# A change to a kernel

A Trainium2 kernel in raw Bass. Each change is traced through the code before it is run; then its result is given, and at the end why.

## The inputs

The reference program's inputs, by name, type and shape:

~~~text
x: float32 [4, 512, 512]
ctx_1024: float32 [4, 512, 256]
L0_attn_w_atten: float32 [1536, 512]
L0_attn_w_proj: float32 [512, 512]
L0_xattn_Wq: float32 [128, 256]
L0_xattn_bq: float32 [128]
L0_xattn_Wk: float32 [128, 256]
L0_xattn_bk: float32 [128]
L0_ffn_W_router: float32 [512, 8]
L0_ffn_We_gate: float32 [8, 512, 352]
L0_ffn_We_up: float32 [8, 512, 352]
L0_ffn_We_down: float32 [8, 352, 512]
L0_ffn_Ws_gate: float32 [512, 704]
L0_ffn_Ws_up: float32 [512, 704]
L0_ffn_Ws_down: float32 [704, 512]
~~~

## The kernel

This version passes the check below. Parts that the changes do not touch are left out, as marked.

~~~python
from contextlib import ExitStack
import numpy as np
import concourse.bass as bass
from concourse import mybir
P = 128
F32 = mybir.dt.float32
F32R = mybir.dt.float32r
I32 = mybir.dt.int32
ALU = mybir.AluOpType
ACT = mybir.ActivationFunctionType
AX_X = mybir.AxisListType.X
BATCHES, TOKENS, DIM = 4, 512, 512
CTX = 256
HEADS, HDIM = 16, 32
EXPERTS, EDIM = 8, 352
SHARED = 2
SLOTS = EXPERTS + SHARED
TT = TOKENS // P
TILES = BATCHES * TT
CC = DIM // P
GROUPS = HEADS * HDIM // P
GH = P // HDIM
STEPS = GROUPS * TT
# ... lines 24 to 27 left out
SLOT_COLS = ROUTED_TILES + 2
GU_SIZE, D_SIZE = SLOTS * 2 * DIM * EDIM, SLOTS * EDIM * DIM
EXP_LAG, INVERT_LAG, TURN_LAG, WEIGH_LAG = 1, 2, 3, 4
HCHUNKS = [(f * P, min(P, EDIM - f * P)) for f in range((EDIM + P - 1) // P)]
NF = len(HCHUNKS)
# ... lines 33 to 35 left out
LOWEST = -3e38
PLACES = STEPS * GH
FFN_PLACE = BATCHES * PLACES + 4
QUERIES, KEYS = (-1, -1, 1, 1), (3, 5, 7, 7)
# ... lines 40 to 46 stand in the diff
SAME_VALUE_COPIES = (13, 16, 24, 26)
# ... lines 48 to 61 stand in the diff
    energy=(12, 13, 15, 16), energy_max=(12, 13, 15, 16), energy_exp=(14, 15, 16, 21), energy_divide=(15, 18, 21, 25),
    attention_turn=(32, 34, 34, 35), attention_copy=(33, 34, 35, 35),
    second_stats=(23, 31, 31, 32), second_variance=(33,), second_scale=(36, 37, 40, 41), second_turn=(40, 41, 42, 43),
# ... lines 65 to 71 stand in the diff
    project=((16, 16, 17, 17), (18, 18, 19, 19), (20, 20, 21, 21), (22, 22, 23, 23)), add_projected=(18, 20, 22, 24),
    second_stats=(19, 21, 23, 25), second_variance=(26,), attention_turn=(25, 26, 27, 27), attention_copy=(25, 26, 27, 28),
# ... lines 74 to 80 stand in the diff
            return stack.enter_context(nc.sbuf_tensor(name, shape, dt))
        def sem(name):
            return stack.enter_context(nc.semaphore(name))
        def under(name, shape, dt=F32):
            with ExitStack() as at:
                return at.enter_context(nc.sbuf_tensor(name, shape, dt))
        with ExitStack() as low:
            xnT_low = low.enter_context(nc.sbuf_tensor("xnT_low", [P, CC, TOKENS], F32R))
            wqk_high = [low.enter_context(nc.sbuf_tensor(f"wqk_high{g}", [P, CC, 2 * P], F32R)) for g in range(GROUPS)]
        acc = sb("acc", [P, TILES, DIM])
        ident = sb("ident", [P, P])
# ... lines 92 to 100 left out
        def sb(name, shape, dt=F32):
            return attention.enter_context(nc.sbuf_tensor(name, shape, dt))
# ... lines 103 to 108 left out
        assert (2 + CC + 4) * TOKENS >= 2 * CC * EDIM + NF * DIM
        def stack_slot(slot):
            return [sb(f"{name}{slot}", [3 * HDIM, GH, TOKENS], F32R) for name in ("qs", "ks")]
        def group_weights(g):
            raw = under(f"wqk{g}", [P, CC, 2 * P])
# ... lines 114 to 140 left out
        bias_sb = sb("bias_sb", [P, 2])
# ... lines 142 to 160 left out
        silu_unused = sb("silu_unused", [P, 1])
# ... lines 162 to 171 left out
        RES = (BATCHES - 1) * TT
        def weight_pieces():
            values = [tuple(w[:, c:c + 2, :] for w in (wv_sb, wv_high, wv_low)) for c in (0, 2)]
            groups = [(wqk[g][:], wqk_high[g][:], wqk_low[g][:]) for g in range(GROUPS)]
            return [groups[0]] + values + groups[1:]
# ... lines 177 to 187 left out
        def sb(name, shape, dt=F32):
            return stack.enter_context(nc.sbuf_tensor(name, shape, dt))
        gu_raw = sb("gu_raw", [P, 2 * CC, EDIM])
        d_raw = sb("d_raw", [P, NF, DIM])
        gu_hi, d_hi, gu_lo, d_lo = [], [], [], []
# ... lines 193 to 198 left out
        class Path:
            def __init__(self, name, xT_bank, buffers):
# ... lines 201 to 211 left out
                self.h_done = sem(name + "_h_done")
                self.hT_mm = sem(name + "_hT_mm")
# ... lines 214 to 216 left out
                self.y_out = sem(name + "_y_out")
        G_BANK, U_BANK, HT_BANK, Y_BANK, COUNT_BANK = 0, 1, 5, 3, 7
        shared = Path("shared", None, 2)
        sg = sb("sg", [P, EDIM])
        hidden = sb("hidden", [P, NF * P])
        h_hi = sb("h_hi", [P, NF, P], F32R)
        h_lo = sb("h_lo", [P, NF, P], F32R)
# ... lines 224 to 236 left out
        both = sb("both", [P, TILES, EXPERTS])
        tots = sb("tots", [P, TILES, EXPERTS])
        before = sb("before", [P, TILES + 1, EXPERTS])
# ... lines 240 to 252 left out
        ps = stack.enter_context(nc.psum_tensor("ps", [P, 8, 512], F32))
        S_BANK, T_BANK, O_BANK, QK_BANK, X_BANK = 0, 2, 4, 5, 6
        HALVES = (slice(0, TOKENS // 2), slice(TOKENS // 2, TOKENS))
# ... lines 256 to 265 left out
        def unit(G, i, half=0):
            return 2 * G + i + 2 if G else 2 * half + i
# ... lines 268 to 274 left out
                return X_BANK + t % 2
            return X_BANK if t % 2 == (b == 1) else QK_BANK
        def first_norm_places(b):
# ... lines 278 to 288 stand in the diff
        TABLE_PLACES = (36, 36, 37, 37, 38, 38, 39, 39)
        LAG, STORE_LAG = 2, 5
        def shared_step(place):
# ... lines 292 to 300 left out
        def group_start(G):
            b, g = divmod(G, GROUPS)
            return b * PLACES + (g - 1) * STEPS if g else (b - 1) * PLACES
        def units_at(place, early_at, first_at, at):
            return [(G, i) for G in range(1, ALL_GROUPS)
                    for i, when in enumerate(early_at[G] if G in early_at else at if G % GROUPS else first_at)
                    if group_start(G) + when == place]
        def chunks_at(place, start, at):
            return [c for c in range(CC) if max(0, start + at[c]) == place]
        def tiles_at(place, start, at):
            return [t for t, when in enumerate(at) if start + when == place]
        def cross_at(place):
            for p in range(BATCHES):
                since = place - (p + 1) * PLACES
# ... lines 315 to 322 left out
        w_high = sem("w_high")
        w_split = sem("w_split")
# ... lines 325 to 333 left out
        v_mm = sem("v_mm")
        v_done = sem("v_done")
        qk_mm = sem("qk_mm")
# ... lines 337 to 394 left out
        y_stored = sem("y_stored")
        y_all = sem("y_all")
        y_cleared = sem("y_cleared")
# ... lines 398 to 403 stand in the diff
        W_LOADS = 5
        STACK = 2 * 3 * 16
        ROUTER_LINKS = 20
        def weight_chunks(gu, d):
            return ([gu[:, i:i + 2, :] for i in range(0, 2 * CC, 2)] +
                    [d[:, 0:NF - 1, :], d[0:HCHUNKS[-1][1], NF - 1, :]])
# ... lines 410 to 416 left out
        out_v = out.rearrange("(t p) d -> p t d", p=P)
# ... lines 418 to 424 left out
        def _(sp):
            def stack_high(G, i, half=0, cols=slice(0, TOKENS), done=stacked):
                sp.wait_ge(rope_high, unit(G, i, half) + 1)
                for j in ((0, 1), (0, 2))[i]:
                    sp.dma_start(stacks[G % 2][i][j * HDIM:(j + 1) * HDIM, :, cols].bitcast(F32),
                                 rope_b[i][:, cols]).then_inc(done, 16)
            def stack_low(G, i, half=0, cols=slice(0, TOKENS), done=stacked):
                j = (2, 1)[i]
                sp.wait_ge(rope_done, unit(G, i, half) + 1)
                sp.dma_start(stacks[G % 2][i][j * HDIM:(j + 1) * HDIM, :, cols].bitcast(F32),
                             rope_a[i][:, cols]).then_inc(done, 16)
# ... lines 436 to 444 left out
            def load_residual(p):
# ... lines 446 to 448 left out
                sp.dma_start(acc[:, RES:RES + TT, :], x_v[p]).then_inc(residual_loaded, 16)
# ... lines 450 to 453 left out
            def store_mixed(p):
                sp.wait_ge(xm_added, p * TT + TT)
                sp.dma_start(mixed_v[:, p * TT:(p + 1) * TT, :], acc[:, RES:RES + TT, :]).then_inc(mixed_stored, 16)
# ... lines 457 to 465 left out
            def load_weights(s):
                if not isinstance(s, int) or s:
                    sp.wait_ge(lo_made, s * WC)
                f0, fn = HCHUNKS[-1]
# ... lines 470 to 472 left out
                sp.dma_start(d_raw[0:fn, NF - 1, :], d_v[bass.ds(s * EDIM + f0, fn), :]).then_inc(raw_loaded, 16)
# ... lines 474 to 503 left out
            for place in range(FFN_PLACE):
# ... lines 505 to 516 left out
                b, at = divmod(place, PLACES)
# ... lines 518 to 526 left out
                if place == LOAD_ACC:
                    sp.wait_ge(qk_mm, unit(ALL_GROUPS - 1, 1) + 1)
                    sp.wait_ge(v_mm, TILES)
                    sp.wait_ge(mixed_stored, 16 * (BATCHES - 2))
                    sp.dma_start(acc[:, 0:2 * TT, :], mixed_v[:, 0:2 * TT, :]).then_inc(acc_loaded, 16)
# ... lines 532 to 547 left out
            sp.dma_start(acc[:, 2 * TT:RES, :], mixed_v[:, 2 * TT:RES, :]).then_inc(acc_loaded, 16)
# ... lines 549 to 560 left out
            def store_tiles(e):
                lo, hi = block_range(sp, e)
                with sp.Fori(lo, hi) as j:
                    sp.wait_ge(routed.y_out, j + 2)
# ... lines 565 to 578 left out
            sp.nop().then_inc(y_all, 1)
            for j in range(TILES + 3, 2 * TILES + STORE_LAG):
                if j < 2 * TILES:
                    load_tokens(j)
# ... lines 583 to 592 stand in the diff
            nc.gpsimd.memset(ident[:], 0.0).then_inc(zeroed, 1)
            nc.gpsimd.memset(power[:], -0.5).then_inc(zeroed, 1)
            pool.wait_ge(zeroed, 3)
            nc.gpsimd.affine_select(out=ident[:], in_=ident[:], compare_op=ALU.not_equal, fill=1.0, base=0,
# ... lines 597 to 610 left out
            def times_sine(G, i, half=0, cols=slice(0, TOKENS)):
                low = rope_a[i][:, cols]
                pool.wait_ge(rope_raw, 2 * unit(G, i, half) + 1)
                nc.gpsimd.tensor_tensor(low, low, sin_sb[:, cols], ALU.mult).then_inc(rope_sine, 1)
            def low_of_sum(G, i, half=0, cols=slice(0, TOKENS)):
# ... lines 616 to 621 stand in the diff
                        root(norm2, p)
                    if since in when["third_variance"]:
                        root(norm3, p)
            first_root(0)
            first_root(1)
            pool.wait_ge(tables_loaded, 32)
            for half in range(2):
                times_sine(0, 0, half, HALVES[half])
                times_sine(0, 1, half, HALVES[half])
                low_of_sum(0, 0, half, HALVES[half])
                low_of_sum(0, 1, half, HALVES[half])
            for place in range(FFN_PLACE):
                for G, i in units_at(place, OWN_RAW, FIRST_ROPE_RAW, ROPE_RAW):
                    times_sine(G, i)
                for G, i in units_at(place, OWN_SUM, FIRST_ROPE_SUM, ROPE_SUM):
# ... lines 637 to 642 stand in the diff
            pool.wait_ge(r_link, BATCHES * ROUTER_LINKS)
            pool.wait_ge(xn3_stored, 16 * BATCHES)
            nc.gpsimd.iota(lanes[:], pattern=[[1, P]], base=0, channel_multiplier=0,
                           allow_small_or_imprecise_dtypes=True).then_inc(consts_b, 1)
# ... lines 647 to 696 left out
        def _(act):
            def copy_turned(norm, k, t, dst, bank):
                act.wait_ge(norm.turned, k * TT + t + 1)
                nc.scalar.copy(dst, ps[:, bank, :].rearrange("p (c n) -> p c n", c=CC)).then_inc(norm.copied, 1)
# ... lines 701 to 703 left out
            pieces = weight_pieces()
            def weight_high(k):
                raw, high, low = pieces[k]
                nc.scalar.copy(high, raw).then_inc(w_high, 1)
# ... lines 708 to 714 left out
            def copy_probsT(n, h):
# ... lines 716 to 719 left out
                nc.scalar.copy(probsT[n % 2][:, h, 0:w], ps[:, T_BANK + h % 2, 0:w]).then_inc(pT_done, 1)
# ... lines 721 to 727 left out
            def copy_values(b, t, bank):
                act.wait_ge(v_mm, b * TT + t + 1)
                if b == 2:
                    act.wait_ge(pv_mm, b * STEPS)
                nc.scalar.copy(value_tile(b, t), ps[:, bank, :].rearrange("p (g n) -> p g n", g=GROUPS)).then_inc(v_done, 1)
            def cross(place):
                for p, since, when in cross_at(place):
                    for i in tiles_at(since, 0, when["context_copy"]):
                        act.wait_ge(qk2_mm, 2 * p + 2)
                        nc.scalar.activation(ctx_sb[:, i, :], ps[:, X_BANK + 1 - i, :], ACT.Identity,
                                             bias=bias_sb[:, i:i + 1], scale=1.0).then_inc(qk2_done, 1)
                    for t in tiles_at(since, 0, when["energy_exp"]):
# ... lines 740 to 745 left out
                        nc.scalar.activation(xn[:, t, :], ps[:, X_BANK + t % 2, :], ACT.Exp, bias=a_nb[:, t:t + 1],
                                             scale=1.0, accum_out=a_sums[:, t:t + 1]).then_inc(e_exp, 1)
                    for t in tiles_at(since, 0, when["attention_copy"]):
                        act.wait_ge(aT_mm, p * TT + t + 1)
                        act.wait_ge(proj_mm, p * TT + TT)
                        nc.scalar.copy(attT[:, :, t * P:(t + 1) * P],
# ... lines 752 to 758 left out
                    for t in tiles_at(since, 0, when["third_copy"]):
                        copy_turned(norm3, p, t, xn_xT[:, t, :, :], X_BANK + t % 2)
                    if since in when["router_copy"]:
                        act.wait_ge(r_mm, p + 1)
# ... lines 763 to 769 stand in the diff
                src, dst = weight_chunks(gu_raw, d_raw)[i], weight_chunks(gu_hi[buf], d_hi[buf])[i]
                nc.scalar.copy(dst, src).then_inc(hi_made, 1)
            def attend(place):
# ... lines 773 to 784 left out
                for b in range(BATCHES):
                    for t in tiles_at(place, b * PLACES, value_places(b)[1]):
                        copy_values(b, t, QK_BANK if b else FIRST_VALUE_BANKS[t])
                for b in range(1, BATCHES):
                    for t in tiles_at(place, (b - 1) * PLACES, first_norm_places(b)["copy"]):
                        copy_first_turned(b, t)
                for k, at in enumerate(SPLIT_WEIGHTS):
                    if place == at:
                        weight_high(k)
                cross(place)
                if place in SPLIT_PLACES:
                    if place == SPLIT_PLACES[0]:
                        act.wait_ge(raw_loaded, RAW)
                        act.wait_ge(s_mm, (ALL_STEPS - TT) * GH)
                    high_part(0, 0, SPLIT_PLACES.index(place))
            def split(n, buf, parts):
                for i in parts:
                    high_part(n, buf, i)
            def turn(path, j):
# ... lines 804 to 810 left out
                nc.scalar.copy(path.xT_hi[buf][:], source.rearrange("p (c n) -> p c n", c=CC)).then_inc(path.xT_hi_done, 1)
            def silu(path, j):
                act.wait_ge(path.gu_mm, j + 1)
                nc.scalar.activation(sg[:], ps[:, G_BANK, 0:EDIM], ACT.Silu).then_inc(path.sg_done, 1)
            def hidden_high(path, j):
                act.wait_ge(path.hT_mm, j + 1)
                nc.scalar.copy(h_hi[:], ps[:, HT_BANK, 0:NF * P].rearrange("p (f n) -> p f n", f=NF))\
                    .then_inc(path.h_hi_done, 1)
            def put_routed(j):
                act.wait_ge(routed.y_mm, j + 1)
                act.wait_ge(y_stored, j * 16 + 16)
                nc.scalar.copy(y_sb[:], ps[:, Y_BANK, :]).then_inc(routed.y_out, 1)
            def stack_first_keys(half, done):
                cols = HALVES[half]
                act.wait_ge(rope_high, unit(0, 1, half) + 1)
                for j in (0, 2):
                    act.dma_start(stacks[0][1][j * HDIM:(j + 1) * HDIM, :, cols].bitcast(F32), rope_b[1][:, cols])\
                        .then_inc(done, 16)
                act.wait_ge(rope_done, unit(0, 1, half) + 1)
                act.dma_start(stacks[0][1][HDIM:2 * HDIM, :, cols].bitcast(F32), rope_a[1][:, cols]).then_inc(done, 16)
            for t in range(TT):
                copy_first_turned(0, t)
            for half, done in enumerate((stacked_first, stacked)):
# ... lines 834 to 836 left out
            turn(shared, 0)
            for place in range(SHARED_PLACES):
                for half in range(2):
                    attend(FFN_PLACE + 2 * place + half)
# ... lines 841 to 854 stand in the diff
                    high_part(1, 1, place - NEXT_SPLIT)
            hidden_high(shared, TILES - 1)
            act.wait_ge(slots_ready, 2)
            for e in range(EXPERTS):
                lo, hi = block_range(act, e)
# ... lines 860 to 868 stand in the diff
                if e == 0:
                    act.wait_ge(shared.y_mm, TILES)
                split(e + 2, e % 2, range(CC, WC))
                with act.Fori(lo + 1, hi) as j:
                    silu(routed, j)
                    turn(routed, j + 1)
                    put_routed(j - 1)
                    hidden_high(routed, j)
            for j in range(TILES, 2 * TILES):
                if j + 1 < 2 * TILES:
                    turn(shared, j + 1)
                silu(shared, j)
# ... lines 881 to 887 stand in the diff
            for _ in range(WARM):
                nc.tensor.matmul(ps[:, S_BANK, 0:P], mask[:, 0:P], mask[:, 0:P], start=True, stop=True)
            pe.wait_ge(consts, 3)
            def turn_tile(norm, k, t, bank):
                pe.wait_ge(norm.scaled, k * TT + t + 1)
                for c in range(CC):
                    part = xn_xT[:, t, c, :] if norm is norm1 else xn[:, t, c * P:(c + 1) * P]
                    last = nc.tensor.transpose(ps[:, bank, c * P:(c + 1) * P], part, ident[:])
                last.then_inc(norm.turned, 1)
            def turn_first(b, t):
                if t < 2:
                    if b == 1 or t == 1:
                        pe.wait_ge(rope_raw, 2 * unit(GROUPS * b - 1, t if b == 1 else 1) + 2)
# ... lines 901 to 922 left out
            def project_qk(G, i, chunks, bank, cols=slice(0, TOKENS)):
                b, g = divmod(G, GROUPS)
                if 0 in chunks and G:
                    if i:
                        before = (G - 1, 1) if bank == X_BANK else (0, 1) if bank == O_BANK else (G, 0)
                        pe.wait_ge(rope_raw, 2 * unit(*before) + 2)
                    elif g == 0:
                        pe.wait_ge(xnT_low_done, (b - 1) * TT + TT)
                    elif G == 1:
                        pe.wait_ge(rope_raw, 2 * unit(0, 0) + 2)
                    elif b == 2 and g == 1:
                        pe.wait_ge(rope_raw, 2 * unit(G - 1, 1) + 2)
                    else:
                        pe.wait_ge(v_done, b * TT + ((0, 2, 4) if b == 2 else (1, 3, 4))[g - 1])
                        if b == 0:
                            pe.wait_ge(rope_raw, 2 * unit(G - 1, 0) + 2)
                if 0 in chunks and b:
                    pe.wait_ge(w_split, WEIGHTS_SPLIT[g])
                at = slice(i * P, (i + 1) * P)
                high, low = wqk_high[g], wqk_low[g]
                products = ((high, xnT_high), (high, xnT_low), (low, xnT_high)) if b else ((wqk[g], xnT),)
                for c in chunks:
                    for k, (w, xT) in enumerate(products):
                        last = nc.tensor.matmul(ps[:, bank, cols], w[:, c, at], xT[:, c, cols],
                                                start=(c == 0 and k == 0), stop=(c == CC - 1 and k == len(products) - 1))
                if CC - 1 in chunks:
                    last.then_inc(qk_mm, 1)
            def values(b, t, chunks, bank=QK_BANK):
                if 0 in chunks:
# ... lines 952 to 954 left out
                    elif t == 0:
                        pe.wait_ge(rope_raw, 2 * unit(GROUPS * b + (b == 2), 1) + 2)
                        pe.wait_ge(w_split, 3)
                    elif b == 2 and t != 2:
                        pe.wait_ge(v_done, b * TT + t)
                    elif t == 1:
                        pe.wait_ge(rope_raw, 2 * unit(GROUPS * b + 1, 1) + 2)
                    elif t == 2 and b != 2:
                        pe.wait_ge(v_done, b * TT + 2)
                    else:
                        pe.wait_ge(rope_raw, 2 * unit(GROUPS * b + 2, 1) + 2)
# ... lines 966 to 970 left out
                if CC - 1 in chunks:
                    v.then_inc(v_mm, 1)
# ... lines 973 to 984 left out
            def turn_probs(n, h):
# ... lines 986 to 992 left out
                for j in range(n % TT + 1):
                    last = nc.tensor.transpose(ps[:, T_BANK + h % 2, j * P:(j + 1) * P],
                                               probs[n % TT][:, h, j * P:(j + 1) * P], ident[:])
                last.then_inc(pT_mm, 1)
# ... lines 997 to 1002 left out
            def weigh(n):
# ... lines 1004 to 1010 left out
                for j in range(i + 1):
                    v = value_tile(b, j)
                    for h in range(GH):
                        last = nc.tensor.matmul(ps[h * HDIM:(h + 1) * HDIM, O_BANK, i * P:(i + 1) * P],
# ... lines 1015 to 1017 left out
                last.then_inc(pv_mm, 1)
# ... lines 1019 to 1033 left out
            def project_context(p, i):
# ... lines 1035 to 1044 left out
                for c in range(NCTX):
                    last = nc.tensor.matmul(ps[:, X_BANK + 1 - i, :], w[:, c, :], ctx_sb[:, c, :],
                                            start=(c == 0), stop=(c == NCTX - 1))
                last.then_inc(qk2_mm, 1)
# ... lines 1049 to 1055 left out
            def turn_attention(p, t):
# ... lines 1057 to 1061 left out
                for c in range(TT):
                    last = nc.tensor.transpose(ps[:, X_BANK + t % 2, c * P:(c + 1) * P],
                                               xn[:, t, c * P:(c + 1) * P], ident[:])
                last.then_inc(aT_mm, 1)
            def mix(p, t, chunks):
# ... lines 1067 to 1076 left out
                for c in chunks:
                    last = nc.tensor.matmul(ps[:, X_BANK + t % 2, :], xn_xT[:, t, c, :], attT[:, c, :],
                                            start=(c == 0), stop=(c == TT - 1))
                if TT - 1 in chunks:
                    last.then_inc(xm_mm, 1)
            def router(p):
                pe.wait_ge(norm3.copied, p * TT + TT)
                for c in range(CC):
                    last = nc.tensor.matmul(ps[c * HDIM:(c + 1) * HDIM, X_BANK, :], wr_sb[:, c, :], xn_xT[:, :, c, :],
                                            start=True, stop=True, skip_group_check=True)
                last.then_inc(r_mm, 1)
            def turn_router(p):
                pe.wait_ge(r_copied, p + 1)
                for t in range(TT):
                    last = nc.tensor.transpose(ps[:, X_BANK, t * P:(t + 1) * P], logits_sb(p)[:, t * P:(t + 1) * P], ident[:])
                last.then_inc(r_turned, 1)
# ... lines 1093 to 1140 left out
                    for t in tiles_at(place, (b - 1) * PLACES, first_norm_places(b)["turn"]):
                        turn_first(b, t)
                cross(place)
            def turn(path, j):
                pe.wait_ge(path.x_loaded, j + 1)
                for c in range(CC):
                    last = nc.tensor.transpose(ps[:, path.xT_bank, c * P:(c + 1) * P], path.x[:, c * P:(c + 1) * P], ident[:])
                last.then_inc(path.x_turned, 1)
            def gate_up(path, j, buf, chunks=range(CC)):
# ... lines 1150 to 1152 left out
                high, low = path.xT_hi[k], path.xT_lo[k]
                for c in chunks:
                    for i, (xT, w) in enumerate(((high, gu_hi[buf]), (high, gu_lo[buf]), (low, gu_hi[buf]))):
                        for m, bank in enumerate((G_BANK, U_BANK)):
                            last = nc.tensor.matmul(ps[:, bank, 0:EDIM], xT[:, c, :], w[:, m * CC + c, :],
                                                    start=(c == 0 and i == 0), stop=(c == CC - 1 and i == 2))
                if chunks[-1] == CC - 1:
                    last.then_inc(path.gu_mm, 1)
            def down(path, j, buf):
                pe.wait_ge(path.hT_done, j + 1)
                for f, (f0, fn) in enumerate(HCHUNKS):
                    for i, (h, w) in enumerate(((h_hi, d_hi[buf]), (h_hi, d_lo[buf]), (h_lo, d_hi[buf]))):
                        last = nc.tensor.matmul(ps[:, Y_BANK, :], h[0:fn, f, :], w[0:fn, f, :],
                                                start=(f == 0 and i == 0), stop=(f == NF - 1 and i == 2))
                last.then_inc(path.y_mm, 1)
            def turn_hidden(path, j):
                pe.wait_ge(path.h_done, j + 1)
                for f in range(NF):
                    last = nc.tensor.transpose(ps[:, HT_BANK, f * P:(f + 1) * P], hidden[:, f * P:(f + 1) * P], ident[:])
                last.then_inc(path.hT_mm, 1)
# ... lines 1173 to 1186 left out
            for place in range(SHARED_PLACES):
# ... lines 1188 to 1196 left out
                for part in tiles_at(place, 0, TABLE_PLACES):
                    pe.wait_ge(columns_made, 1 + part * LANE_PART // TILES)
                    pe.wait_ge(lanes_made, part + 1)
                    for i in range(part * LANE_PART, (part + 1) * LANE_PART):
                        last = nc.tensor.matmul(ps[:, COUNT_BANK, 2 * P:2 * P + SLOT_COLS], in_lane[:, i, :],
                                                in_column[:, i, :], start=(i == 0), stop=(i == 2 * TILES - 1))
                    if part == len(TABLE_PLACES) - 1:
                        last.then_inc(table_mm, 1)
# ... lines 1205 to 1214 left out
                if j >= 0 and step == 2:
                    if j:
                        pe.wait_ge(shared.y_out, j)
                        down(shared, j - 1, 0)
                    turn_hidden(shared, j)
            pe.wait_ge(slots_ready, 2)
            for e in range(EXPERTS):
# ... lines 1222 to 1226 left out
                turn(routed, lo + 1)
                if e == 0:
                    pe.wait_ge(shared.y_out, TILES)
                    down(shared, TILES - 1, 0)
                else:
                    pe.wait_ge(routed.y_out, lo)
                    down(routed, lo - 1, e % 2)
                turn_hidden(routed, lo)
                if e == 0:
                    pe.wait_ge(shared.y_out, TILES + 1)
                with pe.Fori(lo + 1, hi) as j:
                    gate_up(routed, j, (e + 1) % 2)
                    turn(routed, j + 1)
                    pe.wait_ge(routed.y_out, j)
                    down(routed, j - 1, (e + 1) % 2)
                    turn_hidden(routed, j)
            pe.wait_ge(lo_made, SLOTS * WC)
            for j in range(TILES, 2 * TILES):
                gate_up(shared, j, 1)
                if j == TILES:
                    total = pe.value_load(first_i[0:1, EXPERTS:EXPERTS + 1], min_val=EXPERTS * LEAST, max_val=ROUTED_TILES)
                    pe.wait_ge(routed.y_out, total)
                    down(routed, total - 1, 0)
                else:
                    if j == TILES + 1:
                        pe.wait_ge(routed.y_out, total + 1)
                    pe.wait_ge(shared.y_out, j)
# ... lines 1254 to 1260 stand in the diff
            def tile_stats(norm, b, t):
                source = raw_x(t) if norm is norm1 else acc[:, RES + t, :]
                nc.vector.bn_stats(norm.stats[:, t, :], source).then_inc(norm.stats_made, 1)
            def variances(norm, k):
# ... lines 1265 to 1267 left out
                for t in range(TT):
                    nc.vector.bn_aggr(norm.mv[:, t, :], norm.stats[:, t, :]).then_inc(norm.stats_made, 1)
                dve.wait_ge(norm.stats_made, k * per + per)
                nc.vector.tensor_scalar(norm.veps[:], norm.mv[:, :, 1], EPS, None, ALU.add).then_inc(norm.var_made, 1)
            def scale(norm, k, b, t):
                if t == 0:
                    dve.wait_ge(norm.root_made, k + 1 + (norm is norm1 and k > 0))
# ... lines 1275 to 1289 stand in the diff
                if G:
                    dve.wait_ge(stacked_first, STACK)
                    dve.wait_ge(stacked, G * STACK)
                dve.wait_ge(qk_mm, unit(G, i, half) + 1)
                pass_wait(dve)
                nc.vector.stream_shuffle(low, raw, swap).then_inc(rope_raw, 1)
                nc.vector.tensor_tensor(high, raw, cos_sb[:, cols], ALU.mult).then_inc(rope_raw, 1)
            def rope_add(G, i, half=0, cols=slice(0, TOKENS)):
                low, high = rope_a[i][:, cols], rope_b[i][:, cols]
                dve.wait_ge(rope_sine, unit(G, i, half) + 1)
                dve.wait_ge(rope_raw, 2 * unit(G, i, half) + 2)
                nc.vector.tensor_tensor(low, low, high, ALU.add).then_inc(rope_sum, 1)
                dve.wait_ge(rope_sum, unit(G, i, half) + 1)
                nc.vector.tensor_copy(high.bitcast(F32R), low).then_inc(rope_high, 1)
            def mask_and_max(n, h):
# ... lines 1305 to 1309 left out
                nc.vector.tensor_tensor_reduce(probs[n % TT][:, h, 0:w], ps[:, S_BANK + h % 2, 0:w],
                                               mask[:, TOKENS - w:], 1.0, LOWEST, ALU.add, ALU.max,
# ... lines 1312 to 1335 left out
            def add_to_residual(p, t, ready, added):
# ... lines 1337 to 1339 left out
                at = acc[:, RES + t, :]
                nc.vector.tensor_tensor(at, at, ps[:, X_BANK + t % 2, :], ALU.add)\
                    .then_inc(added, 1)
            def first_norm(place):
                b = place // PLACES + 1
                if b < BATCHES:
                    start = (b - 1) * PLACES
                    for t in tiles_at(place, start, first_norm_places(b)["stats"]):
# ... lines 1348 to 1353 left out
                    for t in tiles_at(place, start, first_norm_places(b)["scale"]):
                        scale(norm1, b, b, t)
                    for t in tiles_at(place, start, first_norm_places(b)["low"]):
                        dve.wait_ge(norm1.copied, b * TT + t + 1)
                        cols = slice(t * P, (t + 1) * P)
                        nc.vector.tensor_tensor(xnT_low[:, :, cols], ps[:, first_bank(b, t), :].rearrange("p (c n) -> p c n", c=CC),
                                                xnT_high[:, :, cols].bitcast(F32), ALU.subtract).then_inc(xnT_low_done, 1)
# ... lines 1361 to 1370 left out
            def route(b, part):
# ... lines 1372 to 1379 left out
                if part == 0:
# ... lines 1381 to 1383 left out
                    nc.vector.tensor_tensor(r_t[:], r_lg[:], wide(r_m[:]), ALU.subtract).then_inc(r_shift, 1)
# ... lines 1385 to 1405 left out
            def cross(place):
                for p, since, when in cross_at(place):
# ... lines 1408 to 1435 left out
                    if since in when["route"]:
                        route(p, when["route"].index(since))
            def low_part(n, buf, i):
                dve.wait_ge(hi_made, n * WC + (i + 1))
                src, high, dst = (weight_chunks(gu, d)[i] for gu, d in
                                  ((gu_raw, d_raw), (gu_hi[buf], d_hi[buf]), (gu_lo[buf], d_lo[buf])))
                nc.vector.tensor_tensor(dst, src, high.bitcast(F32), ALU.subtract).then_inc(lo_made, 1)
            def first_stats(half):
# ... lines 1444 to 1450 left out
                for t in tiles:
                    nc.vector.bn_aggr(norm1.mv[:, t, :], norm1.stats[:, t, :]).then_inc(norm1.stats_made, 1)
                dve.wait_ge(norm1.stats_made, 4 * half + 4)
                at = slice(2 * half, 2 * half + 2)
                nc.vector.tensor_scalar(norm1.veps[:, at], norm1.mv[:, at, 1], EPS, None, ALU.add).then_inc(norm1.var_made, 1)
            def attend(place):
# ... lines 1457 to 1464 left out
                    normalise(n // TT)
                for G, i in units_at(place, OWN_RAW, FIRST_ROPE_RAW, ROPE_RAW):
                    rope_products(G, i, qk_bank(G, i))
# ... lines 1468 to 1475 stand in the diff
            for path in (shared, routed):
                dve.nop().then_inc(path.y_out, 1)
            dve.nop().then_inc(y_stored, 16)
# ... lines 1479 to 1484 left out
            def add_choices():
                dve.wait_ge(xn3_stored, 16 * BATCHES)
                nc.vector.tensor_tensor(both[:], onehot[:, 0], onehot[:, 1], ALU.add).then_inc(both_done, 1)
                link(nc.vector.memset(before[:, 0, :], 0.0))
                link(nc.vector.memset(first[:, 0:1], 0.0))
            def count_tokens():
# ... lines 1491 to 1495 left out
                for step in range(TILES.bit_length() - 1):
# ... lines 1497 to 1500 left out
                    link(nc.vector.tensor_tensor(dst[:, by:, :], src[:, by:, :], src[:, 0:TILES - by, :], ALU.add))
            def place_experts():
                link(nc.vector.tensor_tensor(more[:], before[:, TILES, :].unsqueeze(2)
                                             .to_broadcast([P, EXPERTS, TILES - LEAST]), steps[:], ALU.is_gt))
                link(nc.vector.tensor_reduce(nblk[:], more[:], AX_X, ALU.add))
                link(nc.vector.tensor_scalar(nblk[:], nblk[:], float(LEAST), None, ALU.add))
# ... lines 1507 to 1531 left out
            def mark_lanes(part):
                at = slice(part * LANE_PART, (part + 1) * LANE_PART)
# ... lines 1534 to 1536 left out
            def turn(path, j):
# ... lines 1538 to 1540 left out
                nc.vector.tensor_tensor(path.xT_lo[buf][:], source.rearrange("p (c n) -> p c n", c=CC),
                                        path.xT_hi[buf][:].bitcast(F32), ALU.subtract).then_inc(path.xT_done, 1)
            def gate_by_up(path, j):
                dve.wait_ge(path.sg_done, j + 1)
                nc.vector.tensor_tensor(hidden[:, 0:EDIM], sg[:], ps[:, U_BANK, 0:EDIM], ALU.mult).then_inc(path.h_done, 1)
            def hidden_low(path, j):
                dve.wait_ge(path.h_hi_done, j + 1)
                nc.vector.tensor_tensor(h_lo[:], ps[:, HT_BANK, 0:NF * P].rearrange("p (f n) -> p f n", f=NF),
                                        h_hi[:].bitcast(F32), ALU.subtract).then_inc(path.hT_done, 1)
            def add_shared(j):
                dve.wait_ge(shared.y_mm, j + 1)
                if j == 0:
                    dve.wait_ge(acc_loaded, 32)
                if j >= TILES:
                    dve.wait_ge(shared.y_out, j - TILES + 2)
                nc.vector.tensor_tensor(acc[:, j % TILES, :], acc[:, j % TILES, :], ps[:, Y_BANK, :], ALU.add)\
                    .then_inc(shared.y_out, 1)
            def add_picked(t):
                dve.wait_ge(pick_loaded[t % 2], (t // 2) * 32 + 32)
                if t < TILES - 1:
                    dve.wait_ge(shared.y_out, TILES + t + 2)
                else:
                    dve.wait_ge(shared.y_out, t + 2)
                for k in range(2):
                    nc.vector.scalar_tensor_tensor(
                        out=acc[:, t, :], in0=picked[:, t % 2, k, :], scalar=weight[:, k, t:t + 1], in1=acc[:, t, :],
                        op0=ALU.mult, op1=ALU.add).then_inc(acc_link, 1)
# ... lines 1568 to 1588 left out
            nc.vector.memset(hidden[:, EDIM:NF * P], 0.0).then_inc(padded, 1)
            dve.wait_ge(padded, 1)
            turn(shared, 0)
            for place in range(SHARED_PLACES):
# ... lines 1593 to 1597 left out
                if j >= 0 and step == 2:
                    gate_by_up(shared, j)
                    if j == TILES - 1:
                        turn(routed, 0)
                if j >= 1 and step == 0:
                    if j >= 2:
                        add_shared(j - 2)
                    hidden_low(shared, j - 1)
# ... lines 1606 to 1617 left out
                if place in COLUMN_PLACES:
                    mark_columns(COLUMN_PLACES.index(place))
                for part, at in enumerate(LANE_PLACES):
                    if place == at:
# ... lines 1622 to 1625 left out
                if place - NEXT_SPLIT in range(WC):
                    low_part(1, 1, place - NEXT_SPLIT)
            add_shared(TILES - 2)
            hidden_low(shared, TILES - 1)
            for e in range(EXPERTS):
# ... lines 1631 to 1640 stand in the diff
                for i in range(CC, WC):
                    low_part(e + 2, e % 2, i)
                with dve.Fori(lo + 1, hi) as j:
                    gate_by_up(routed, j)
                    turn(routed, j + 1)
                    hidden_low(routed, j)
            for j in range(TILES, 2 * TILES):
                if j + 1 < 2 * TILES:
                    turn(shared, j + 1)
# ... lines 1650 to 1656 stand in the diff
                        add_picked(t - LAG)
                    elif t == TILES // 2:
                        add_picked(t - LAG)
                        add_picked(t - 1)
# ... lines 1661 to 1667 stand in the diff
    by_feature = np.repeat(np.arange(HDIM // 2), 2)
    sign = np.tile(np.array([-1.0, 1.0], np.float32), HDIM // 2)
    cos = np.cos(angle)[:, by_feature].T
# ... lines 1671 to 1676 left out
def kernel(**inputs):
# ... lines 1678 to 1682 left out
    gate, up = (np.split(i[n], SHARED, axis=1) for n in ("L0_ffn_Ws_gate", "L0_ffn_Ws_up"))
    first_gu, second_gu = (np.stack([g, u])[None] for g, u in zip(gate, up))
    first_d, second_d = (d[None] for d in np.split(i["L0_ffn_Ws_down"], SHARED, axis=0))
# ... lines 1686 to 1703 left out
~~~

## The check

Each version is built for the chip and then run in the instruction-level simulator with its race detector on. The run must end, and the outputs must be finite and agree with the reference within bounds. A version can fail by a data race, a semaphore race, a deadlock, NaN or inf, wrong values, a read of memory that it has not written, or a refusal by the build. The simulator fills memory that was never written with NaN and refuses most reads of bytes that still belong to an earlier tile. The race detector takes semaphore waits and drains, with what follows from them, as order. Queue order serves between TensorE's matmuls and transposes, except in the row-tile case below; on another engine it does not order a compute instruction's write after an earlier compute instruction's read, whatever the distance. It also counts as data races, when nothing orders them, two engines on one PSUM bank and 32-partition quadrant, reads included; two matmuls from different row tiles of one tiling mode into one bank and quadrant; and two Pool instructions in which different Q7 cores both read or both write the same 16 partitions, the cores being counted from each operand's start partition. A wait on an engine's compute instruction covers its earlier compute instructions. Most reads of SBUF or PSUM bytes last written under another tensor's name are refused, padding included.

## Change 1, to the kernel above

~~~diff
--- before.py
+++ after.py
@@ -40,7 +40,7 @@
 ROPE_RAW, ROPE_SUM = (1, 7), (4, 9)
 FIRST_QUERIES, FIRST_KEYS = (45, 45, 46, 47), (50, 51, 51, 52)
 FIRST_ROPE_RAW, FIRST_ROPE_SUM = (47, 53), (49, 55)
-SPLIT_WEIGHTS = (28, 46, 52, 57, 70, 78)
+SPLIT_WEIGHTS = (18, 46, 52, 57, 70, 78)
 VALUES = ((-5, -5, -3, -3), (9, 9, 10, 10), (11, 12, 12, 14), (24, 24, 25, 26))
 VALUE_COPIES = (-3, 10, 14, 26)
 SAME_VALUES = ((9, 9, 10, 11), (14, 15, 15, 16), (24, 24, 24, 24), (25, 25, 26, 26))
@@ -48,14 +48,14 @@
 OWN_QUERIES = {1: (1, 1, 1, 4), 2: (-2, -2, -1, 0), 3: (-11, -9, -6, -2), 4: (46, 47, 47, 48),
                10: (1, 1, 2, 2), 15: (-1, -1, 1, 1)}
 OWN_KEYS = {1: (3, 7, 7, 7), 2: (0, 2, 3, 3), 3: (-1, 1, 3, 3), 4: (48, 49, 51, 51), 10: (4, 5, 7, 7), 15: (3, 3, 4, 5)}
-OWN_RAW = {1: (5, 8), 2: (0, 5), 3: (0, 7), 4: (49, 55), 10: (2, 7), 15: (1, 5)}
-OWN_SUM = {1: (7, 10), 2: (3, 8), 3: (3, 9), 4: (51, 57), 10: (5, 9), 15: (3, 7)}
+OWN_RAW = {1: (5, 8), 2: (0, 5), 3: (0, 7), 4: (49, 55), 10: (2, 7), 15: (1, 6)}
+OWN_SUM = {1: (7, 10), 2: (3, 8), 3: (3, 9), 4: (51, 57), 10: (5, 9), 15: (3, 8)}
 FIRST_VALUES = ((-1, -1, -1, -1), (5, 7, 7, 9), (9, 10, 10, 10), (10, 10, 12, 13))
 FIRST_VALUE_COPIES = (-1, 10, 11, 14)
-LN1 = dict(stats=(13, 15, 17, 19), variance=(22,), scale=(25, 27, 28, 29), turn=(39, 40, 41, 42), copy=(39, 40, 41, 42),
-           low=(40, 41, 42, 43))
-FIRST_LN1 = dict(LN1, stats=(22, 25, 27, 29), variance=(31,), scale=(33, 34, 35, 36), turn=(40, 41, 42, 43), copy=(40, 41, 42, 43),
-                 low=(41, 42, 43, 44))
+LN1 = dict(stats=(13, 15, 17, 19), variance=(22,), scale=(25, 27, 28, 29), turn=(39, 40, 42, 43), copy=(39, 40, 42, 43),
+           low=(40, 41, 43, 44))
+FIRST_LN1 = dict(LN1, stats=(22, 25, 27, 29), variance=(31,), scale=(34, 36, 37, 38), turn=(40, 41, 43, 44), copy=(40, 41, 43, 44),
+                 low=(41, 42, 44, 45))
 CROSS = dict(
     project=((17, 18, 19, 19), (23, 24, 25, 26), (22, 23, 25, 30), (30, 31, 31, 32)), add_projected=(20, 26, 31, 32),
     context=(2, 8), context_copy=(7, 9),
@@ -65,7 +65,7 @@
     second_copy=(40, 41, 42, 43),
     mix=((44, 44, 45, 45), (46, 46, 49, 49), (47, 47, 53, 55), (55, 55, 57, 57)), add_mixed=(46, 49, 55, 57),
     third_stats=(47, 51, 55, 58), third_variance=(59,), third_scale=(60, 60, 60, 63), third_turn=(61, 61, 62, 65),
-    third_copy=(61, 62, 63, 64), store_mixed=(59,), store=(63,), store_turned=(67,), router=(67,), router_copy=(68,), router_turn=(69,), route=(70, 72, 87))
+    third_copy=(61, 62, 63, 64), store_mixed=(59,), store=(63,), store_turned=(67,), router=(67,), router_copy=(68,), router_turn=(69,), route=(70, 72, 87), route_exp=(70,))
 LAST_CROSS = dict(
     CROSS, context=(2, 7), context_copy=(7, 9), energy=(10, 11, 14, 15), energy_max=(10, 11, 14, 15),
     energy_exp=(12, 14, 15, 16), energy_divide=(14, 18, 19, 20),
@@ -74,7 +74,7 @@
     second_scale=(28, 28, 29, 29), second_turn=(30, 30, 31, 31), second_copy=(30, 31, 31, 32),
     mix=((33, 33, 34, 34), (35, 35, 36, 36), (37, 37, 38, 38), (39, 39, 40, 40)), add_mixed=(35, 37, 39, 41),
     third_stats=(36, 38, 40, 42), third_variance=(43,), third_scale=(45, 45, 46, 46), third_turn=(47, 47, 48, 48),
-    third_copy=(47, 48, 48, 49), store_mixed=(), router=(50,), router_copy=(50,), router_turn=(52,), route=(52, 53, 54))
+    third_copy=(47, 48, 48, 49), store_mixed=(), router=(50,), router_copy=(51,), router_turn=(52,), route=(53, 55, 56), route_exp=(54,))
 def build(nc, x, ctxT, waT, wpT, wqT, wkT, bq, bk, wr, we, cosT, sinT, out):
     with ExitStack() as stack:
         def sb(name, shape, dt=F32):
@@ -278,11 +278,13 @@
             return LN1 if b > 1 else FIRST_LN1
         def second_bank(p, t):
             return X_BANK + (t % 2 if p == BATCHES - 1 else 1)
-        SPLIT_PLACES = tuple((BATCHES - 1) * PLACES + at for at in (54, 56, 58, 60, 62, 64))
+        SPLIT_PLACES = tuple((BATCHES - 1) * PLACES + at for at in (51, 52, 53, 55, 65, 67))
         CONSTS, LANE_PART = 7, 4
         WARM = 13
         SHARED_PLACES = 1 + 3 * TILES
         NEXT_SPLIT = 15
+        SILU_PLACES = (1, 25)
+        SOONER = 3
         BOTH_PLACE, COUNT_PLACE, SUM_PLACE, EXPERT_PLACE, ROW_PLACE, SLOT_PLACE = 27, 28, 29, 30, 31, 32
         COLUMN_PLACES = (33, 34)
         LANE_PLACES = (33, 34, 35, 35, 36, 36, 37, 37)
@@ -398,6 +400,10 @@
         pick_loaded = [sem("pick_loaded0"), sem("pick_loaded1")]
         acc_link = sem("acc_link")
         stored = sem("stored")
+        last_high = sem("last_high")
+        last_low = sem("last_low")
+        last_y = sem("last_y")
+        last_out = sem("last_out")
         waited = sem("waited")
         def pass_wait(eng):
             eng.nop().then_inc(waited, 1)
@@ -583,10 +589,12 @@
                 t = j - TILES - STORE_LAG
                 if t >= 0:
                     sp.wait_ge(acc_link, 2 * (t + 1))
-                    if t == TILES - 1:
-                        sp.wait_ge(shared.y_out, 2 * TILES + 1)
-                    sp.dma_start(out_v[:, t, :], acc[:, t, :]).then_inc(stored, 16)
-            sp.wait_ge(stored, 16 * TILES)
+                    if t < TILES - 1:
+                        sp.dma_start(out_v[:, t, :], acc[:, t, :]).then_inc(stored, 16)
+            for half, cols in enumerate(HALVES):
+                sp.wait_ge(last_out, half + 1)
+                sp.dma_start(out_v[:, TILES - 1, cols], acc[:, TILES - 1, cols]).then_inc(stored, 16)
+            sp.wait_ge(stored, 16 * (TILES + 1))
         @block.gpsimd
         def _(pool):
             nc.gpsimd.memset(mask[:], 0.0).then_inc(zeroed, 1)
@@ -616,6 +624,15 @@
                 low, high = rope_a[i][:, cols], rope_b[i][:, cols]
                 pool.wait_ge(rope_high, unit(G, i, half) + 1)
                 nc.gpsimd.tensor_tensor(low.bitcast(F32R), low, high, ALU.subtract).then_inc(rope_done, 1)
+            pieces = weight_pieces()
+            def weight_low(k):
+                raw, high, low = pieces[k]
+                pool.wait_ge(w_high, k + 1)
+                if k in (1, 2):
+                    pool.wait_ge(v_mm, TT)
+                else:
+                    pool.wait_ge(qk_mm, unit(max(k - 2, 0), 1, 1 if k == 0 else 0) + 1)
+                nc.gpsimd.tensor_tensor(low, raw, high.bitcast(F32), ALU.subtract).then_inc(w_split, 1)
             def cross(place):
                 for p, since, when in cross_at(place):
                     if since in when["second_variance"]:
@@ -637,6 +654,8 @@
                     low_of_sum(G, i)
                 if place // PLACES < BATCHES - 1 and place % PLACES in (LN1 if place // PLACES else FIRST_LN1)["variance"]:
                     root(norm1, place // PLACES + 1)
+                if place - 1 in SPLIT_WEIGHTS:
+                    weight_low(SPLIT_WEIGHTS.index(place - 1))
                 cross(place)
             for place in range(FFN_PLACE, FFN_PLACE + 2 * SHARED_PLACES):
                 cross(place)
@@ -763,7 +782,7 @@
                         if p < BATCHES - 1:
                             act.wait_ge(xn3_stored, 16 * (p + 1))
                         nc.scalar.copy(logits_sb(p), ps[:, X_BANK, :]).then_inc(r_copied, 1)
-                    if since == when["route"][0]:
+                    if since in when["route_exp"]:
                         act.wait_ge(r_shift, p + 1)
                         nc.scalar.activation(r_sc[:], r_t[:], ACT.Exp).then_inc(r_exp, 1)
             def high_part(n, buf, i):
@@ -841,14 +860,14 @@
                 j, step = shared_step(place)
                 if j >= 0 and step == 1:
                     turn(shared, j + 1)
-                    if j == 0:
-                        nc.scalar.activation(silu_unused[:], bias_sb[:, 0:1], ACT.Silu)
                 if j >= 0 and step == 2:
                     silu(shared, j)
                     if j == TILES - 1:
                         turn(routed, 0)
                 if j >= 1 and step == 0:
                     hidden_high(shared, j - 1)
+                if place in SILU_PLACES:
+                    nc.scalar.activation(silu_unused[:], bias_sb[:, 0:1], ACT.Silu)
                 if place - NEXT_SPLIT in range(WC):
                     if place == NEXT_SPLIT:
                         act.wait_ge(raw_loaded, 2 * RAW)
@@ -860,9 +879,10 @@
                 if e == 0:
                     lo = 0
                 act.wait_ge(raw_loaded, (e + 3) * RAW)
-                split(e + 2, e % 2, range(CC))
+                split(e + 2, e % 2, range(SOONER))
                 silu(routed, lo)
                 turn(routed, lo + 1)
+                split(e + 2, e % 2, range(SOONER, CC))
                 if e:
                     put_routed(lo - 1)
                 hidden_high(routed, lo)
@@ -881,7 +901,11 @@
                 if j == TILES:
                     total = act.value_load(first_i[0:1, EXPERTS:EXPERTS + 1], min_val=EXPERTS * LEAST, max_val=ROUTED_TILES)
                     put_routed(total - 1)
-                hidden_high(shared, j)
+                if j < 2 * TILES - 1:
+                    hidden_high(shared, j)
+            act.wait_ge(shared.hT_mm, 2 * TILES)
+            for f in range(NF):
+                nc.scalar.copy(h_hi[:, f, :], ps[:, HT_BANK, f * P:(f + 1) * P]).then_inc(last_high, 1)
         @block.tensor
         def _(pe):
             pe.wait_ge(zeroed, 1)
@@ -1254,7 +1278,14 @@
                     down(shared, j - 1, 1)
                 turn_hidden(shared, j)
             pe.wait_ge(shared.y_out, 2 * TILES)
-            down(shared, 2 * TILES - 1, 1)
+            for half, cols in enumerate(HALVES):
+                for f, (f0, fn) in enumerate(HCHUNKS):
+                    if half == 0:
+                        pe.wait_ge(last_low, f + 1)
+                    for i, (h, w) in enumerate(((h_hi, d_hi[1]), (h_hi, d_lo[1]), (h_lo, d_hi[1]))):
+                        last = nc.tensor.matmul(ps[:, Y_BANK, cols], h[0:fn, f, :], w[0:fn, f, cols],
+                                                start=(f == 0 and i == 0), stop=(f == NF - 1 and i == 2))
+                last.then_inc(last_y, 1)
         @block.vector
         def _(dve):
             dve.wait_ge(consts, 3)
@@ -1275,15 +1306,6 @@
                 source, dst = (raw_x(t), raw_x(t)) if norm is norm1 else (acc[:, RES + t, :], xn[:, t, :])
                 nc.vector.tensor_scalar(dst, source, norm.mv[:, t, 0:1], norm.rstd[:, t:t + 1],
                                         ALU.subtract, ALU.mult).then_inc(norm.scaled, 1)
-            pieces = weight_pieces()
-            def weight_low(k):
-                raw, high, low = pieces[k]
-                dve.wait_ge(w_high, k + 1)
-                if k in (1, 2):
-                    dve.wait_ge(v_mm, TT)
-                else:
-                    dve.wait_ge(qk_mm, unit(max(k - 2, 0), 1, 1 if k == 0 else 0) + 1)
-                nc.vector.tensor_tensor(low, raw, high.bitcast(F32), ALU.subtract).then_inc(w_split, 1)
             swap = [i ^ GH for i in range(32)]
             def rope_products(G, i, bank, half=0, cols=slice(0, TOKENS)):
                 raw, low, high = ps[:, bank, cols], rope_a[i][:, cols], rope_b[i][:, cols]
@@ -1468,8 +1490,6 @@
                 for G, i in units_at(place, OWN_SUM, FIRST_ROPE_SUM, ROPE_SUM):
                     rope_add(G, i)
                 first_norm(place)
-                if place - 2 in SPLIT_WEIGHTS:
-                    weight_low(SPLIT_WEIGHTS.index(place - 2))
                 cross(place)
                 if place - 1 in SPLIT_PLACES:
                     low_part(0, 0, SPLIT_PLACES.index(place - 1))
@@ -1631,10 +1651,12 @@
                 lo, hi = block_range(dve, e)
                 if e == 0:
                     lo = 0
-                for i in range(CC):
+                for i in range(SOONER):
                     low_part(e + 2, e % 2, i)
                 gate_by_up(routed, lo)
                 turn(routed, lo + 1)
+                for i in range(SOONER, CC):
+                    low_part(e + 2, e % 2, i)
                 if e == 0:
                     add_shared(TILES - 1)
                 hidden_low(routed, lo)
@@ -1650,7 +1672,13 @@
                 gate_by_up(shared, j)
                 if j > TILES:
                     add_shared(j - 1)
-                hidden_low(shared, j)
+                if j < 2 * TILES - 1:
+                    hidden_low(shared, j)
+                else:
+                    for f in range(NF):
+                        dve.wait_ge(last_high, f + 1)
+                        nc.vector.tensor_tensor(h_lo[:, f, :], ps[:, HT_BANK, f * P:(f + 1) * P], h_hi[:, f, :].bitcast(F32),
+                                                ALU.subtract).then_inc(last_low, 1)
                 t = j - TILES
                 if t >= LAG:
                     if t < TILES // 2:
@@ -1661,7 +1689,10 @@
                     else:
                         add_picked(t - 1)
             add_picked(TILES - 1)
-            add_shared(2 * TILES - 1)
+            for half, cols in enumerate(HALVES):
+                dve.wait_ge(last_y, half + 1)
+                at = acc[:, TILES - 1, cols]
+                nc.vector.tensor_tensor(at, at, ps[:, Y_BANK, cols], ALU.add).then_inc(last_out, 1)
 def rope_tables():
     theta = (1.0 / np.float32(10000.0) ** (np.arange(0, HDIM, 2, dtype=np.float32) / np.float32(HDIM))).astype(np.float32)
     angle = np.outer(np.arange(TOKENS, dtype=np.float32), theta).astype(np.float32)
~~~

### Trace

1. Hunks in order.
- `SPLIT_WEIGHTS[0]` 28 to 18; `OWN_RAW`, `OWN_SUM` of group 15 later by one; `LN1`, `FIRST_LN1` scale, turn, copy, low later.
- `CROSS`, `LAST_CROSS`: new key `route_exp`; last `router_copy` 51, `route` (53, 55, 56).
- `SPLIT_PLACES` now 192 + (51, 52, 53, 55, 65, 67); new `SILU_PLACES`, `SOONER = 3`.
- New semaphores `last_high`, `last_low`, `last_y`, `last_out`.
- SP: tile 15 of `acc` stored in two `HALVES` behind `last_out`; `stored` awaited at 272.
- `weight_low` moves from VectorE to Pool, one place after `weight_high`; `w_high`, `w_split`, `v_mm`, `qk_mm`.
- ACT: router Exp at `route_exp`; dummy Silu twice on `silu_unused`; `split` cut at 3; last `hidden_high` cut into NF copies from `HT_BANK`.
- PE: last `down` cut into two column halves of `Y_BANK`.
- DVE: `low_part` cut at 3; last `hidden_low` cut into NF parts from `HT_BANK`; last `add_shared` cut into halves from `Y_BANK`.

2. Numbers. PLACES = 16 * 4 = 64. EDIM = 352 gives HCHUNKS (0,128), (128,128), (256,96), so NF = 3. `HT_BANK` = 5 holds 384 fp32 columns, within one 512-column bank. `Y_BANK` = 3. `HALVES` = 0:256 and 256:512, which also tile DIM = 512.

3. `weight_low` on Pool. Operands `low`, `raw`, `high` are SBUF tensors starting at partition 0, so no PSUM operand and each Q7 core stays on its own 16 partitions. The output is F32R; `low_of_sum` already issues `nc.gpsimd.tensor_tensor(low.bitcast(F32R), ...)`, a Pool write of that dtype in printed code. `pool.wait_ge(w_high, k + 1)` orders the read of `high` after ACT's copy. Pool is now the sole incrementer of `w_split`, k = 0..5 in order, so the counts PE waits on keep their meaning.

4. k = 0 at place 19 waits `qk_mm >= unit(0, 1, 1) + 1 = 4`, the four first-group units, issued before the loop over places. k = 1, 2 at places 47, 53 wait `v_mm >= 4`; `FIRST_VALUES` ends at place 13. k = 3 at place 58 waits `unit(1, 1) + 1 = 6`; k = 5 at place 79 waits `unit(3, 1) + 1 = 10`, and group 3 starts at 2 * 16 = 32. All producers come earlier on PE. ACT's `weight_high(0)` at 18 overwrites `wqk_high[0]` with no wait of its own.

5. Router Exp. For p < 3, `route_exp` = 70 equals the old `route[0]` = 70: same place. For the last batch DVE part 0 is at 53, ACT waits `r_shift` at 54, part 1 is at 55: producer before consumer in each case. `router` 50, `router_copy` 51, `router_turn` 52 ascend likewise, with `r_mm` and `r_copied` as waits.

6. `SPLIT_PLACES`. The first is 192 + 51 = 243, where ACT waits `s_mm >= (64 - 4) * 4 = 240`. Scores up to index 239 are issued near place 239; the score schedule is in lines left out. The last, 259, is below FFN_PLACE = 260, and DVE's `low_part` follows at 260, inside the later `attend` calls.

7. Dummy Silu. Two ACT writes of `silu_unused`, at places 1 and 25, neither with an increment. Is the second write ordered after the first? Between them ACT runs `silu(shared, j)`, which increments `sg_done`; DVE waits on it and increments `h_done`, PE waits on that and increments `hT_mm`, and ACT waits `hT_mm` in `hidden_high`. A wait on an ACT compute instruction covers its earlier compute instructions, so this chain orders place 1 before place 25.

8. `SOONER`. ACT: parts 0..2, `silu`, `turn`, part 3, then parts 4, 5. DVE mirrors it, and `low_part` waits `hi_made >= n * WC + i + 1`. The increments stay in part order. ACT's part 3 follows `turn(routed, lo + 1)`, and DVE reaches its part 3 only after its own `turn`, so no DVE wait precedes work that ACT needs.

9. Last hidden split, j = 31. ACT waits `shared.hT_mm >= 32`, then issues three copies: `ps[:, 5, 0:128]`, `ps[:, 5, 128:256]`, `ps[:, 5, 256:384]`, raising `last_high` to 1, 2, 3. DVE:
- f = 0: `dve.wait_ge(last_high, 1)`, reads `ps[:, 5, 0:128]`.
- f = 1: waits 2, reads `ps[:, 5, 128:256]`.
- f = 2: waits 3, reads `ps[:, 5, 256:384]`.
What orders DVE's f = 0 read against ACT's f = 1 copy? The wait at 1 covers only the first copy. ACT has no wait between its three copies, so nothing from DVE reaches it. Both read bank 5 on all 128 partitions, all four quadrants. The Trainium skill, "PSUM — Partial Sum Buffer", states that two engines on one bank and quadrant collide, a ScalarE read with a VectorE read included, and also at disjoint columns. The check counts that as a data race. In the old code `hidden_low` waited on `h_hi_done` after one copy of all 384 columns, which kept the engines apart. Now DVE f = 0 is unordered with ACT f = 1 and 2, and DVE f = 1 with ACT f = 2.

10. Last `down`. PE waits `shared.y_out >= 32`, then per chunk `last_low >= f + 1`, which through `last_high` also covers `h_hi`. Half 0 writes `ps[:, 3, 0:256]` and raises `last_y` to 1; half 1 writes `ps[:, 3, 256:512]` with no wait. The second `start=True` clears bits, not data, and the first group is finished, so the values hold. DVE waits `last_y >= 1` and reads `ps[:, 3, 0:256]` while PE's nine matmuls of half 1 write bank 3. No wait on `last_out` exists on PE. This is a second same-bank pair, TensorE write against VectorE read.

11. `acc[:, 15, :]`. `add_picked(15)` writes it last on DVE, then the half adds read and write it after only `last_y`. The removed `add_shared(31)` carried `dve.wait_ge(shared.y_out, 17)`, which did not cover `add_picked(15)`; whether lines 1568 onward wait on `acc_link` is left out.

12. SP. Fifteen whole stores plus two halves give 17 * 16 = 272, matching the final wait. `last_out` reaches 2, and t = 15 still waits `acc_link >= 32`.

13. Weighing. No cycle shows in the printed waits of steps 4 to 8, and no operand found is illegal. Step 9 leaves ACT and DVE on bank 5 with no ordering on any schedule, and step 10 does the same for PE and DVE on bank 3, later in the run. The schedule shifts rest partly on unprinted lines and could fault sooner. The forecast is a data race, first met as the bank 5 conflict between the `last_high` copies and the `last_low` subtractions.

Verdict before the run: it fails with a data race (chance of passing: 3 in 100).

### Result

The version failed with a data race.

~~~text
PsumBankConflict: PSUM bank conflict (core 0): DVE READ(ps) and the earlier Activation READ(ps) both use PSUM bank 5, partitions 0-31, and nothing orders them: the earlier instruction is Activation instruction #1009 and engine DVE is only synchronized with Activation instructions through #1007.
Prior Instruction I-3066 : ACT TensorCopy out=[dt.float32r@h_hi_set+256:[[384, 128], [1, 128]]] in=[dt.float32@ps_set+2816:[[4096, 128], [1, 128]]]  update:S[last_high]++1
Current Instruction I-12976 : DVE TensorTensor wait:S[last_high]>=1 out=[dt.float32r@h_lo_set:[[384, 128], [1, 128]]] in=[dt.float32@ps_set+2560:[[4096, 128], [1, 128]], dt.float32@h_hi_set:[[384, 128], [1, 128]]] op=AluOpType.subtract  update:S[last_low]++1
~~~

## Trying a fix

Step 9 found it: ACT #1009 reads bank 5 at 2816, chunk f = 2, while DVE at 2560, synchronized through #1007, reads f = 0. `last_high` must reach NF before DVE reads. Step 10's bank 3 pair needs separate banks; `G_BANK` is free after `h_done`.

~~~diff
--- before.py
+++ after.py
@@ -1284,5 +1284,5 @@
                         pe.wait_ge(last_low, f + 1)
                     for i, (h, w) in enumerate(((h_hi, d_hi[1]), (h_hi, d_lo[1]), (h_lo, d_hi[1]))):
-                        last = nc.tensor.matmul(ps[:, Y_BANK, cols], h[0:fn, f, :], w[0:fn, f, cols],
+                        last = nc.tensor.matmul(ps[:, (Y_BANK, G_BANK)[half], cols], h[0:fn, f, :], w[0:fn, f, cols],
                                                 start=(f == 0 and i == 0), stop=(f == NF - 1 and i == 2))
                 last.then_inc(last_y, 1)
@@ -1677,5 +1677,5 @@
                 else:
                     for f in range(NF):
-                        dve.wait_ge(last_high, f + 1)
+                        dve.wait_ge(last_high, NF)
                         nc.vector.tensor_tensor(h_lo[:, f, :], ps[:, HT_BANK, f * P:(f + 1) * P], h_hi[:, f, :].bitcast(F32),
                                                 ALU.subtract).then_inc(last_low, 1)
@@ -1693,5 +1693,5 @@
                 dve.wait_ge(last_y, half + 1)
                 at = acc[:, TILES - 1, cols]
-                nc.vector.tensor_tensor(at, at, ps[:, Y_BANK, cols], ALU.add).then_inc(last_out, 1)
+                nc.vector.tensor_tensor(at, at, ps[:, (Y_BANK, G_BANK)[half], cols], ALU.add).then_inc(last_out, 1)
 def rope_tables():
     theta = (1.0 / np.float32(10000.0) ** (np.arange(0, HDIM, 2, dtype=np.float32) / np.float32(HDIM))).astype(np.float32)
~~~

All three ACT copies now precede DVE's first read of bank 5. Half 1 goes to bank 0, whose last reader, `silu`, is ordered before PE through `sg_done` and `h_done`, so DVE can read bank 3 meanwhile. Counts stay the same, no wait points backwards, and no space is added. The remaining risk is a fault in the tail that the first stop hid, such as the order of `add_picked(15)` before the half adds. Chance of passing: 86 in 100.

The patched version passed the check.

The run confirms the patch as a whole, in the simulator and not on a chip. It cures the fault: with one bank and no wait of ScalarE on VectorE between the copies, the wait at NF is needed. It gives up the overlap of ScalarE's later copies with VectorE's subtractions. Transposing each part into its own bank would keep it. Half 1 of `down` can still overlap with the add of half 0, but the `G_BANK` hunk was not tested alone and no message reports bank 3. The bank 3 pair did not strictly need separate banks: a wait of VectorE for `last_y` at 2 before its first add would also order it, without that overlap.

## Why change 1 failed

The deciding rule is in the Trainium skill, "PSUM — Partial Sum Buffer": two engines on one bank and quadrant collide, read against read and disjoint columns included. Before the change, `hidden_low` waited on `h_hi_done`, raised by one copy of all 384 columns, and `add_shared` waited on `y_mm`, raised after the whole `down`. By that page a chip is harmed when the accesses overlap: status 1004 and mostly wrong data (not run).

The trace in hindsight. Step 9 decided it; of the pairs it names, the message shows part 0 against part 2. Step 1 is false in "`LN1`, `FIRST_LN1` scale, turn, copy, low later": `LN1` keeps scale (25, 27, 28, 29). The counts 4, 6, 10, 240, 259, 17 and 272 recount, 240 with `ALL_STEPS` taken as 64, which is not printed. Steps 3, 6, 7 and 11 rested on left-out lines: the low weights' dtype, the score schedule, `shared_step`, the order after `add_picked(15)`. The patched version keeps those edits and passes, which closes these doubts for the simulator only. Step 10's bank 3 conflict was not run alone.

To carry over. When one PSUM evacuation is cut into column parts so that a second engine can start after the first part, check whether the parts share a bank and quadrant: a wait per part leaves the later parts unordered with the second engine's access, even read against read.
